# A change to a kernel

A Trainium2 kernel in raw Bass. Each change is traced through the code before it is run; then its result is given, and at the end why.

## The inputs

The reference program's inputs, by name, type and shape:

~~~text
L0_attn_x: float32 [8, 512, 128]
L0_attn_W_q: float32 [128, 128]
L0_attn_W_dkv: float32 [128, 32]
L0_attn_W_uk: float32 [32, 128]
L0_attn_W_uv: float32 [32, 128]
L0_attn_W_o: float32 [128, 128]
L0_attn_ln_gamma: float32 [32]
L0_attn_ln_beta: float32 [32]
L0_ffn_router_weight: float32 [32, 128]
L0_ffn_router_bias: float32 [32]
L0_ffn_gate_w: float32 [32, 64, 128]
L0_ffn_up_w: float32 [32, 64, 128]
L0_ffn_down_w: float32 [32, 128, 64]
L0_ffn_shared_gate_w: float32 [128, 128]
L0_ffn_shared_up_w: float32 [128, 128]
L0_ffn_shared_down_w: float32 [128, 128]
L1_attn_w_ln1: float32 [128]
L1_attn_w_ln2: float32 [128]
L1_attn_W_qkvz: float32 [128, 3072]
L1_attn_W_ba: float32 [128, 16]
L1_attn_conv_w: float32 [2048, 4]
L1_attn_dt_bias: float32 [8]
L1_attn_A_log: float32 [8]
L1_attn_gate_norm_w: float32 [128]
L1_attn_W_out: float32 [1024, 128]
L1_attn_W_router: float32 [128, 8]
L1_attn_W_gate_e: float32 [8, 128, 64]
L1_attn_W_up_e: float32 [8, 128, 64]
L1_attn_W_down_e: float32 [8, 64, 128]
L1_ffn_w_router: float32 [128, 8]
L1_ffn_w1: float32 [8, 128, 512]
L1_ffn_b1: float32 [8, 512]
L1_ffn_w2: float32 [8, 512, 128]
L1_ffn_b2: float32 [8, 128]
~~~

## The kernel

This version passes the check below. Parts that the changes do not touch are left out, as marked.

~~~python
from contextlib import ExitStack
import numpy as np
import concourse.bass as bass
from concourse import mybir
F32 = mybir.dt.float32
BF16 = mybir.dt.bfloat16
ALU = mybir.AluOpType
ACT = mybir.ActivationFunctionType
AX = mybir.AxisListType.X
P = 128
LOOPS = 8
B, S, D = 8, 512, 128
NT = S // P
NH, HD = 16, 8
# ... lines 15 to 19 left out
HK, HV = 4, 8
NQKV = 2 * HK + HV
E1, I1 = 8, 64
PR1 = E1 * I1 // P
EF, IF = 8, 512
FC = IF // P
# ... lines 26 to 59 left out
    def at(self, b, n):
        return self.sem, b * self.per + (n + self.base)
# ... lines 62 to 69 left out
def schedule_l0():
    order, n = [("gu", 0), ("route",)], 0
# ... lines 72 to 82 left out
    order += [("pv", NQ - 1), ("nd",), ("attn_out",)]
    return order
# ... lines 85 to 100 stand in the diff
        last = c - 1
        order += [("sw", c), ("so1", c)] + steps(c, 3) + ([("nrm1", last)] if c else []) + [("kt", c)] + steps(c, 4)
# ... lines 103 to 120 stand in the diff
    x_v = x_in.rearrange("b (t p) d -> b p t d", p=P)
    out_v = out.rearrange("b (t p) d -> b p t d", p=P)
    mid_v = mid.rearrange("b (t p) d -> b p t d", p=P)
    with ExitStack() as ctx:
# ... lines 125 to 133 left out
        W = {n: sb("w_" + n, shape, dt) for n, (shape, dt) in WEIGHTS.items() if n not in FIRST}
        bank = [ctx.enter_context(nc.psum_tensor(f"bank{i}", [P, 512], F32)) for i in range(8)]
# ... lines 136 to 140 left out
        at = [0]
        def cut(shape, dt=F32, parts=P):
# ... lines 143 to 157 left out
        wring = sb("wring", [P, 2, FC * P + FC * D])
# ... lines 159 to 164 left out
        top2 = sb("top2", [P, NT, 8])
        tmp36 = sb("tmp36", [P, NT, E0 + 4])
        pad8 = sb("pad8", [P, NT, EF + 6])
        neg_a = sb("neg_a", [P, HV])
# ... lines 169 to 188 left out
        at[0] = l0_end - 10 * S
# ... lines 190 to 193 left out
        at[0] = 0
        xn1 = cut([NT, D]); zz = cut([NT, D]); xn1T = cut([S]); zT = cut([S])
        ssq = cut([NT]); rz = cut([NT])
        ba = cut([NT, 2 * HV]); aab = cut([NT, HV]); sp = cut([NT, HV]); beta = cut([NT, HV]); gg = cut([NT, HV])
        eG = cut([3, NT, HV])
        lf = cut([NT, EF]); pf = cut([NT, EF]); mrf = cut([NT, EF + 6]); wf = cut([NT, EF]); red4 = cut([NT]); rec4 = cut([NT])
        wfT = cut([S], parts=EF)
        gT = cut([P], parts=NT * HV)
        sse = cut([NT, 8]); rr = cut([NT, 8]); rk2 = cut([NT, HK]); rq2 = cut([NT, HK]); rqs = cut([NT, HK]); rn = cut([NT, HK])
        nlam = cut([NT, HV]); lamD = cut([NT, HV]); ng0 = cut([NT, HV]); so8 = cut([HV]); rc8 = cut([HV])
        XT = cut([NT, HV, P]); NTr = cut([NT, HV, P]); QKD = cut([NT, HV, P])
        qkT = cut([2 * HK, S]); vT = cut([HV, S])
# ... lines 206 to 215 left out
        GH = cut([2, S]); facc = cut([NT, D])
        SQ = vb.rearrange("p (u a) b -> p u (a b)", u=2)
        here = at[0]
        CV = cut([4, S])
        end = at[0]
        at[0] = here
        L64 = [cut([4, P]) for _ in range(2)]
        X = [cut([4 * P]) for _ in range(2)]
        A = [cut([4 * P]) for _ in range(2)]
# ... lines 225 to 240 stand in the diff
            p_gate1 p_up1 p_wb1 a_sg1 v_hid1 p_down1 p_fh a_gh p_fo v_fo v_mid v_link1""".split()
# ... lines 242 to 253 left out
        def _(sp_):
            for n in EARLY:
                sp_.dma_start(W[n][:], weights[n]).then_inc(s["weights_a"].sem, 16)
            sp_.dma_start(x[:, :, :], x_v[0]).then_inc(s["x_in"].sem, 16)
# ... lines 258 to 262 left out
                    sp_.wait_ge(s["g_init"].sem, 3)
# ... lines 264 to 283 left out
            sp_.dma_start(x1[:, :, :], mid_v[0]).then_inc(s["d_x1"].sem, 16)
            with sp_.Fori(0, LOOPS) as b:
                def expert(e):
                    sp_.wait_ge(*s["p_fo"].at(b, FC * max(e - 1, 0)))
                    sp_.dma_start(wring[:, e % 2, :], w_last[e]).then_inc(*s[f"d_w{e % 2}"].up16)
                def blocks(t, k, pairs):
                    return [(t[BS * k:BS * k + BS, 2 * c0:2 * c0 + 2 * n, :, BS * k:BS * k + BS].rearrange("j c h i -> j (c h) i"),
                             (2 * c0 * HV * NB + k) * BS * BS, 2 * n * HV) for c0, n in pairs]
                def scratch_blocks(scr, offset, count):
                    return bass.AP(tensor=scr.tensor, offset=offset, ap=[[BS, BS], [NB * BS * BS, count], [1, BS]])
                expert(0)
                expert(1)
                sp_.wait_ge(*s["v_gT"].at(b, 1))
                sp_.dma_start(scrg, gT).then_inc(*s["d_gs"].up16)
                sp_.wait_ge(*s["d_gs"].at(b, 16))
# ... lines 299 to 305 stand in the diff
                        for src, offset, count in blocks(NTr, k, [(pair, 1)]):
# ... lines 307 to 321 stand in the diff
                sp_.wait_ge(*s["out_ready"].at(b, 1))
                sp_.dma_start(out_v[bass.ds(b, 1)].rearrange("a p t d -> p (a t) d"), facc).then_inc(*s["out_dma"].up16)
            sp_.wait_ge(*s["out_dma"].at(LOOPS, 0))
            sp_.wait_ge(*s["d_x1"].at(LOOPS, 16))
        @block.tensor
        def _(pe):
            mm = nc.tensor.matmul
            pe.wait_ge(s["weights_a"].sem, 16 * len(EARLY))
            pe.wait_ge(s["setup_v"].sem, 2)
            with pe.Fori(0, LOOPS) as b:
                met = {}
                def need(name, n):
                    if met.get(name, 0) < n:
                        pe.wait_ge(*s[name].at(b, n))
                        met[name] = n
                def after(name, n, i):
                    need(name, n)
                    return bank[i]
                def tr(dst, src, k=P):
                    return nc.tensor.transpose(dst, src, W["ident"][0:k, 0:k])
# ... lines 342 to 382 left out
                        pe.wait_ge(s["weights_m"].sem, 16 * len(MIDDLE))
# ... lines 384 to 462 left out
            pe.wait_ge(s["weights_b"].sem, 16 * len(LATE))
            pe.wait_ge(*s["v_x1"].at(LOOPS, 0))
            with pe.Fori(0, LOOPS) as b:
                met = {}
                def need(name, n):
                    if met.get(name, 0) < n:
                        pe.wait_ge(*s[name].at(b, n))
                        met[name] = n
                def after(name, n, i):
                    need(name, n)
                    return bank[i]
                def tr(dst, src, k=P):
                    return nc.tensor.transpose(dst, src, W["ident"][0:k, 0:k])
# ... lines 476 to 480 left out
                last.then_inc(*s["p_xn1T"].up)
# ... lines 482 to 488 stand in the diff
                    last = tr(bk[:, t * P:(t + 1) * P], zz[:, t, :])
                last.then_inc(*s["p_zT"].up)
                pe.wait_ge(*s["v_zT"].at(b, 1))
                for t in range(NT):
# ... lines 493 to 521 stand in the diff
                                      start=True, stop=True)
                        last.then_inc(*s["p_ss"].up)
# ... lines 524 to 530 stand in the diff
                            rhs = qkT[:, 2 * i + kh:2 * i + kh + HK + 1:HK, cs]
                            last = mm(bk[:, kh * 2 * P:(kh + 1) * 2 * P], qkT[:, HK + 2 * i + kh, cs], rhs,
                                      start=True, stop=True)
# ... lines 534 to 540 stand in the diff
                def cv(c):
# ... lines 542 to 548 left out
                def inv(c, half, st):
                    a, v, up = f"a_inv{half}", f"v_inv{half}", s[f"p_inv{half}"]
                    a0, v0 = INV_A * c, INV_V * c
                    hs = [4 * half + j for j in range(4)]
                    c4 = [slice(j * P, (j + 1) * P) for j in range(4)]
# ... lines 554 to 561 stand in the diff
                        need("g_L", 2 * c + half + 1)
# ... lines 563 to 592 left out
                def so1(c):
                    if c:
                        for i in range(2):
# ... lines 596 to 598 left out
                                          State[:, 4 * i + 2 * kh:4 * i + 2 * kh + 2, :], start=True, stop=True)
# ... lines 600 to 606 stand in the diff
                def sdl(c):
# ... lines 608 to 634 left out
                def ct(c):
                    for i in range(2):
# ... lines 637 to 643 stand in the diff
                def swo(c):
                    pe.wait_ge(*s["a_ct"].at(b, 2 * c + 2))
                    bk = bank[6]
# ... lines 647 to 678 stand in the diff
                        last = mm(bk[:, t * E1:(t + 1) * E1], hT[:, t * P:(t + 1) * P], W["r1"][:], start=True, stop=True)
                    last.then_inc(*s["p_r1"].up)
                    need("a_ct", 2 * NT)
# ... lines 682 to 687 stand in the diff
                        last = tr(bk[0:E1, t * P:(t + 1) * P], wr[:, t, :])
                    last.then_inc(*s["p_w1T"].up)
                def down1(p):
                    pe.wait_ge(*s["v_hid1"].at(b, 2 * p + 2))
                    for t in range(NT):
                        last = mm(bank[7][:, t * P:(t + 1) * P], HID1[:, p % 2, t * P:(t + 1) * P], W["de1"][:, p, :],
# ... lines 694 to 702 stand in the diff
                    bk = after(*((("v_o", 2 * NT - 1), ("v_h", NT))[p] if p < 2 else ("v_hid1", 2 * p - 2)), 4 + 2 * (p % 2))
# ... lines 704 to 712 stand in the diff
        @block.scalar
        def _(act):
            fn = nc.scalar.activation
# ... lines 716 to 718 left out
            act.wait_ge(s["weights_a"].sem, 16 * len(EARLY))
            fn(neg_a[:, :], W["alog"][:], ACT.Exp).then_inc(s["setup_a"].sem, 1)
            act.wait_ge(s["setup_v"].sem, 2)
            with act.Fori(0, LOOPS) as b:
# ... lines 723 to 729 left out
                act.wait_ge(s["g_init"].sem, 3)
# ... lines 731 to 745 left out
                steps = {"gu": gu, "exp": expo}
                for step in L0:
                    steps.get(step[0], nothing)(*step[1:])
            act.wait_ge(s["weights_b"].sem, 16 * len(LATE))
            act.wait_ge(*s["v_x1"].at(LOOPS, 0))
# ... lines 751 to 784 stand in the diff
                def cz(c):
                    if c == 2:
                        act.wait_ge(*s["d_xs"].at(b, 16))
# ... lines 788 to 791 left out
                def cv(c):
# ... lines 793 to 830 left out
                def ct(c):
                    if c:
                        act.wait_ge(*s["p_wout"].at(b, c))
                    for i in range(2):
                        act.wait_ge(*s["p_ct"].at(b, 2 * c + i + 1))
                        fn(coreT[:, 4 * i:4 * i + 4, :].rearrange("p a b -> p (a b)"), bank[6 + i][:, :], ACT.Copy
                           ).then_inc(*s["a_ct"].up)
                def ffn(f):
# ... lines 839 to 847 stand in the diff
                    act.wait_ge(*s["p_gate1"].at(b, p + 1))
# ... lines 849 to 856 stand in the diff
        def _(pool):
            tt = nc.gpsimd.tensor_tensor
            pool.wait_ge(s["setup_v"].sem, 2)
            def flat(a):
                return a
            nc.gpsimd.memset(V32, 0.0).then_inc(s["g_init"].sem, 1)
            nc.gpsimd.memset(KS, 1.0).then_inc(s["g_init"].sem, 1)
            wait_alone(pool, s["g_init"].sem, 1)
            nc.gpsimd.memset(V32[:, :, :, HD:HD + 1], 1.0).then_inc(s["g_init"].sem, 1)
# ... lines 866 to 870 left out
            pool.wait_ge(s["weights_b"].sem, 16 * len(LATE))
            pool.wait_ge(*s["v_x1"].at(LOOPS, 0))
            with pool.Fori(0, LOOPS) as b:
                pool.wait_ge(*s["v_var1"].at(b, 1))
# ... lines 875 to 881 stand in the diff
                def gam():
                    pool.wait_ge(*s["v_st"].at(b, 1))
                    for i in range(2 * NT):
                        pool.wait_ge(*s["a_gam"].at(b, i + 1))
# ... lines 886 to 888 left out
                def inv(c, half, st):
# ... lines 890 to 898 left out
                def nrm0(c):
                    if c:
                        pool.wait_ge(*s["p_ct"].at(b, 2 * c))
                    for i in range(2):
                        pool.wait_ge(*s["v_o"].at(b, 2 * c + i + 1))
                        part = oo[:, 4 * i:4 * i + 4, :]
                        tt(core[:, 4 * i:4 * i + 4, :], part, part, ALU.mult).then_inc(*s["g_so"].up)
# ... lines 906 to 915 stand in the diff
        def _(dve):
# ... lines 917 to 920 left out
            v.memset(junk[:], 0.0).then_inc(s["setup_v"].sem, 1)
            dve.wait_ge(s["setup_v"].sem, 1)
            dve.wait_ge(s["weights_a"].sem, 16 * len(EARLY))
            dve.wait_ge(s["setup_a"].sem, 1)
# ... lines 925 to 928 left out
            dve.wait_ge(s["setup_v"].sem, 2)
            with dve.Fori(0, LOOPS) as b:
                def link(ins, alone=False):
                    ins.then_inc(*s["v_link"].up)
                    if alone:
                        wait_alone(dve, *s["v_link"].at(b, s["v_link"].n))
                    else:
                        dve.wait_ge(*s["v_link"].at(b, s["v_link"].n))
# ... lines 937 to 955 left out
                def pick(src, k, topk, padded, n, res):
                    for t in range(NT):
                        last = v.max(top[:, t, :], padded[:, t, 0:n])
                    link(last)
                    link(v.tensor_copy(topk[:, :, 0:k], top[:, :, 0:k]), alone=True)
                    for t in range(NT):
                        last = v.match_replace(res[:, t, :], topk[:, t, :], padded[:, t, :], 1.0e30)
                    link(last)
                    link(v.tensor_tensor(res[:, :, 0:n], res[:, :, 0:n], padded[:, :, 0:n], ALU.not_equal))
# ... lines 965 to 988 left out
                v.tensor_scalar(latT, bank[4][0:LAT, :], W["gam"][:, 0:1], W["bet"][:, 0:1], ALU.mult, ALU.add
                                ).then_inc(*s["v_latT"].up)
# ... lines 991 to 1076 left out
            dve.wait_ge(s["weights_b"].sem, 16 * len(LATE))
# ... lines 1078 to 1080 left out
            with dve.Fori(0, LOOPS) as b:
                def link(ins, alone=False):
                    ins.then_inc(*s["v_link1"].up)
                    if alone:
                        wait_alone(dve, *s["v_link1"].at(b, s["v_link1"].n))
                    else:
                        dve.wait_ge(*s["v_link1"].at(b, s["v_link1"].n))
# ... lines 1088 to 1101 left out
                def pick(src, k, topk, padded, n, res):
                    for t in range(NT):
                        last = v.max(top[:, t, :], padded[:, t, 0:n])
                    link(last)
                    link(v.tensor_copy(topk[:, :, 0:k], top[:, :, 0:k]), alone=True)
                    for t in range(NT):
                        last = v.match_replace(res[:, t, :], topk[:, t, :], padded[:, t, :], 1.0e30)
                    link(last)
                    link(v.tensor_tensor(res[:, :, 0:n], res[:, :, 0:n], padded[:, :, 0:n], ALU.not_equal))
                def ms(src, ready):
                    for t in range(NT):
                        last = v.tensor_tensor_reduce(junk[:, t, :], src[:, t, :], src[:, t, :], 1.0, 0.0, ALU.mult, ALU.add,
# ... lines 1114 to 1119 stand in the diff
                for t in range(NT):
# ... lines 1121 to 1123 left out
                ms(xn1, "v_ms1")
# ... lines 1125 to 1130 stand in the diff
                ps = bank[1][:, 0:64].rearrange("p (t n) -> p t n", t=NT)
# ... lines 1132 to 1161 stand in the diff
                                dve.wait_ge(*s["a_cv"].at(b, m + 1))
                            else:
                                dve.wait_ge(*s["v_tap"].at(b, 2 * m0 + 2 * (k - 2) + m - m0 + 1))
                            cv = CV[:, m % 4, :]
                            ins = v.scalar_tensor_tensor(out=cv[:, k:S], in0=bank[2 + m % 4][:, 0:S - k],
# ... lines 1167 to 1183 stand in the diff
                    dve.wait_ge(*s["p_ss"].at(b, 2 * HK))
                    v.tensor_scalar(sse.rearrange("p a b -> p (a b)"), bank[1][:, 0:8 * NT], EPS1, None, ALU.add
                                    ).then_inc(*s["v_sse"].up)
                    dve.wait_ge(*s["v_sse"].at(b, 1))
                    v.reciprocal(rq2, sse[:, :, 0:HK])
                    link(v.reciprocal(rk2, sse[:, :, HK:2 * HK]))
                    b4 = lambda a: a.rearrange("p c (k r) -> p (c k) r", r=2)
                    rk2b = rk2.rearrange("p c k -> p (c k)").unsqueeze(2).broadcast_to((P, NT * HK, 2))
                    v.scalar_tensor_tensor(out=b4(nlam), in0=rk2b, scalar=-1.0, in1=b4(beta), op0=ALU.mult, op1=ALU.mult
                                           ).then_inc(*s["v_st"].up)
# ... lines 1194 to 1200 left out
                    v.tensor_tensor(rn, sse[:, :, HK:2 * HK], rr[:, :, HK:2 * HK], ALU.mult).then_inc(*s["v_st"].up)
# ... lines 1202 to 1282 left out
                            v.tensor_scalar(dst, bank[4 + i][:, :], -1.0, None, ALU.mult).then_inc(*s["v_o"].up)
# ... lines 1284 to 1302 left out
                        last.then_inc(*s["v_core"].up)
# ... lines 1304 to 1340 stand in the diff
                    link(v.tensor_reduce(red4, lf, AX, ALU.add))
# ... lines 1342 to 1348 left out
                def moe1(p):
                    dve.wait_ge(*s["a_sg1"].at(b, p + 1))
                    dve.wait_ge(*s["p_up1"].at(b, p + 1))
                    if p >= 2:
# ... lines 1353 to 1359 stand in the diff
                    v.tensor_tensor(HID1[:, p % 2, :], HDT1[:, p % 2, :], bank[4 + 2 * (p % 2)][:, :], ALU.mult
# ... lines 1361 to 1371 stand in the diff
        for name, g in signals.items():
            sizes[name] = g.n
INV_P, INV_V, INV_A = 6, 3, 4
def constants():
    c = {}
    d = np.arange(P) % HD
    half = HD // 2
    inv = (1.0 / 10000.0 ** (np.arange(half, dtype=np.float32) / half)).astype(np.float32)
# ... lines 1380 to 1442 left out
               nc.dram_tensor("scrx", (P, BS * BS), F32, kind="Internal").ap())
# ... lines 1444 to 1467 left out
~~~

## The check

Each version is built for the chip and then run in the instruction-level simulator with its race detector on. The run must end, and the outputs must be finite and agree with the reference within bounds. A version can fail by a data race, a semaphore race, a deadlock, NaN or inf, wrong values, a read of memory that it has not written, or a refusal by the build. The simulator fills memory that was never written with NaN and refuses most reads of bytes that still belong to an earlier tile. The race detector takes semaphore waits and drains, with what follows from them, as order. Queue order serves between TensorE's matmuls and transposes, except in the row-tile case below; on another engine it does not order a compute instruction's write after an earlier compute instruction's read, whatever the distance. It also counts as data races, when nothing orders them, two engines on one PSUM bank and 32-partition quadrant, reads included; two matmuls from different row tiles of one tiling mode into one bank and quadrant; and two Pool instructions in which different Q7 cores both read or both write the same 16 partitions, the cores being counted from each operand's start partition. A wait on an engine's compute instruction covers its earlier compute instructions. Most reads of SBUF or PSUM bytes last written under another tensor's name are refused, padding included.

## Change 1, to the kernel above

~~~diff
--- before.py
+++ after.py
@@ -85,16 +85,29 @@
 BS = 32
 NB = P // BS
 SUBS = ((0, 6), (6, 12), (12, 20), (20, 31))
+HBANK = (7, 7, 7, 7, 7, 2, 2, 2)
+OBANK = (6, 3, 6, 3, 6, 3, 5, 3)
 def schedule_l1():
-    F = ("ffn",)
-    qkv = lambda m: [("qkv", m)]
-    order = qkv(0) + qkv(2) + qkv(4) + [("ssq", 0)] + qkv(6) + [("ssq", 2)] + qkv(8) + [("ssq", 4)]
-    order += [("scan",), ("ssq", 6), ("stat",), ("gam",)] + qkv(10)
-    order += [("prep", 0), ("prep", 1), ("prep", 2), ("prep", 3), ("stat2",)]
-    order += qkv(12) + qkv(14) + qkv(16) + [("cz", 0), ("cz", 1), ("cv", 0)]
-    for i in range(len(SUBS)):
-        order += [("sub", i)] + [F] * 7
-    order += [("cz", 2), ("cz", 3)] + [F] * 4
+    made = [0, 0]
+    def ffn(n):
+        steps = []
+        for _ in range(n):
+            steps.append(("fh", made[0]))
+            made[0] += 1
+            if made[0] - made[1] > 1:
+                steps.append(("fo", made[1]))
+                made[1] += 1
+        return steps
+    def ffn_rest():
+        made[1] += 1
+        return [("fo", made[1] - 1)]
+    order = [("qkv", 0), ("taps", 0), ("gg",), ("qkv", 2), ("silu", 0), ("gc",), ("taps", 2), ("qkv", 4), ("silu", 2), ("taps", 4), ("ssq", 0)]
+    order += [("qkv", 6), ("silu", 4), ("taps", 6), ("ssq", 2), ("silu", 6), ("scan", 0), ("ssq", 4), ("ssq", 6), ("stat",)]
+    order += [("scan", 1), ("gam",), ("prep", 0), ("prep", 1), ("qkv", 8), ("prep", 2), ("prep", 3), ("rr",), ("qkv", 10)]
+    order += [("taps", 8)] + ffn(2) + [("taps", 10)] + ffn(2) + [("silu", 8), ("qkv", 12), ("taps", 12), ("silu", 10), ("qkv", 14)]
+    order += [("taps", 14), ("silu", 12), ("wfT",), ("silu", 14), ("cz", 0), ("cz", 1), ("stat2",), ("cv", 0), ("sub", 0)]
+    order += ffn(5) + [("sub", 1), ("facc", 0)] + ffn(4) + [("sub", 2), ("facc", 1)] + ffn(3) + [("sub", 3), ("facc", 2)]
+    order += ffn(1) + [("cz", 2), ("cz", 3)] + ffn(3) + [("facc", 3)] + ffn_rest() + [("facc", 4)]
     steps = lambda c, *sts: [("inv", c, half, st) for st in sts for half in range(2)] if c < NT else []
     order += steps(0, 0, 1, 2)
     for c in range(NT):
@@ -103,18 +116,10 @@
         order += ([("nrm2", last), ("ct", last)] if c else []) + steps(c, 5) + ([("swo", last)] if c else [])
         order += [("sdl", c)] + steps(c + 1, 0, 1) + [("ss", c), ("so2", c)] + steps(c + 1, 2)
         order += ([("cv", c + 1)] if c < NT - 1 else []) + [("nrm0", c)]
-    order += [("nrm1", NT - 1), ("nrm2", NT - 1), ("ct", NT - 1), ("swo", NT - 1)]
-    order += [("ffn_last",), ("hidden",)]
+    order += ffn(4) + [("nrm1", NT - 1), ("nrm2", NT - 1)] + ffn(1) + [("ct", NT - 1), ("facc", 5)] + ffn(1) + [("swo", NT - 1), ("h1",)] + ffn(3)
+    order += [("h2",), ("facc", 6), ("h3",)] + ffn(1) + [("h4",)] + ffn(2) + ffn_rest() + [("h5",), ("facc", 7)]
     order += [("moe1", p) for p in range(PR1)] + [("moe1_last",)]
-    f = 0
-    for i, step in enumerate(order):
-        if step == F:
-            order[i] = ("ffn", f)
-            f += 1
-    assert f == EF * FC, f
-    at = next(i for i, step in enumerate(order) if step[0] == "inv")
-    order.remove(("ffn_last",))
-    order.insert(at, ("ffn_last",))
+    assert made == [EF * FC, EF * FC], made
     return order
 def build(nc, x_in, w_last, out, weights, scratch, per, sizes):
     scrq, scrk, scrm, mid, scrg, scrn, scrx = scratch
@@ -225,16 +230,16 @@
         core = junk
         l1_end = max(end, at[0])
         assert max(l0_end, l1_end) <= ARENA, (l0_end, l1_end)
-        hT, hbuf = xn1T, zz
+        hT, hbuf = qkT[:, 0, :], zz
         SG1, HDT1, HID1 = CV, coreT.rearrange("p (u a) b -> p u (a b)", u=2), GH
         wr = lf; wt1 = wfT
-        names = """x_in d_mid d_x1 d_w0 d_w1 d_gs d_gr d_n d_blk d_xs d_xt a_xr g_init weights_a weights_m weights_b setup_v setup_a out_ready out_dma
+        names = """x_in d_mid d_x1 d_w0 d_w1 d_gs d_gr d_n d_blk d_xs d_xt d_xu a_xr g_init weights_a weights_m weights_b setup_v setup_a out_ready out_dma
             v_link v_var g_rstd v_xn p_xnT a_xnT p_q p_lat v_q v_k v_lat p_latT v_latT p_k p_v a_v
             v_lvar g_lrstd a_lexp v_lsfc v_w0 p_w0T v_w96 v_qs3 v_ks3 d_scrq d_scrk d_q d_k
             p_gate p_up p_wb a_sg v_t v_hid p_down p_max v_max v_nm p_mT v_nm3 d_scrm d_m
             p_score a_p p_o v_os p_nd v_att p_acc v_x1""".split()
         late_names = """v_var1 g_rstd1 v_xn1 v_ms1 g_rz v_z p_xn1T a_xn1T p_zT v_zT p_ba a_eb v_ab a_eab a_sp v_g p_gc a_eG v_gT
-            v_lm a_fe v_wf p_wfT v_wfT p_qkv a_cv v_tap v_cv a_qkv a_sq p_ss v_sse g_rr v_st v_scan a_gam g_gam p_kk v_prep
+            p_rf v_lm a_fe v_wf p_wfT v_wfT p_qkv a_cv v_tap v_cv a_qkv a_sq p_ss v_sse g_rr v_st v_scan a_gam g_gam p_kk v_prep
             v_sub p_z a_sz p_vt a_vb p_inv0 p_inv1 v_inv0 v_inv1 a_inv0 a_inv1 g_L
             p_w v_R p_o1 a_o1 p_kt v_kd p_dl a_u p_o2 v_o p_s v_S g_so v_so v_sr g_rc v_core p_ct a_ct p_wout
             v_h v_ms2 g_rz2 v_h2 p_hT v_hT p_r1 v_lm1 a_fe1 v_w1r p_w1T v_w96b
@@ -299,7 +304,6 @@
                 for c in range(NT):
                     part = bass.AP(tensor=scrg.tensor, offset=c * HV * P, ap=[[0, P], [1, HV * P]])
                     sp_.dma_start(Gam[:, 2 * c:2 * c + 2, :].rearrange("p a b -> p (a b)"), part).then_inc(*s["d_gr"].up16)
-                expert(2)
                 for pair in range(2):
                     sp_.wait_ge(*s["v_prep"].at(b, 4 * pair + 4))
                     for k in range(NB):
@@ -307,15 +311,19 @@
                             sp_.dma_start(scratch_blocks(scrn, offset, count), src).then_inc(*s["d_n"].up16)
                 sp_.wait_ge(*s["d_n"].at(b, 2 * NB * 16))
                 sp_.dma_start(M.rearrange("p a b -> p (a b)"), scrn).then_inc(*s["d_blk"].up16)
-                for e in range(3, 7):
+                for e in range(2, 5):
                     expert(e)
                 sp_.wait_ge(*s["v_sub"].at(b, 1))
                 sp_.dma_start(scrx, Xs.rearrange("p a b -> p (a b)")).then_inc(*s["d_xs"].up16)
                 sp_.wait_ge(*s["d_xs"].at(b, 16))
                 for k in range(NB):
-                    for dst, offset, count in blocks(XT, k, [(0, 2)]):
+                    for dst, offset, count in blocks(XT, k, [(0, 1)]):
                         sp_.dma_start(dst, scratch_blocks(scrx, offset, count)).then_inc(*s["d_xt"].up16)
-                expert(7)
+                for k in range(NB):
+                    for dst, offset, count in blocks(XT, k, [(1, 1)]):
+                        sp_.dma_start(dst, scratch_blocks(scrx, offset, count)).then_inc(*s["d_xu"].up16)
+                for e in range(5, EF):
+                    expert(e)
                 sp_.wait_ge(*s["v_mid"].at(b, 1))
                 sp_.dma_start(x1[:, :, :], mid_v[bass.ds((b + 1) % LOOPS, 1)].rearrange("a p t d -> p (a t) d")
                               ).then_inc(*s["d_x1"].up16)
@@ -482,7 +490,8 @@
                 pe.wait_ge(*s["a_xn1T"].at(b, 1))
                 small = bank[1]
                 for t in range(NT):
-                    mm(small[:, 64 + t * EF:64 + (t + 1) * EF], xn1T[:, t * P:(t + 1) * P], W["rf"][:], start=True, stop=True)
+                    last = mm(bank[5][:, t * EF:(t + 1) * EF], xn1T[:, t * P:(t + 1) * P], W["rf"][:], start=True, stop=True)
+                last.then_inc(*s["p_rf"].up)
                 bk = bank[2]
                 for t in range(NT):
                     pe.wait_ge(*s["v_z"].at(b, t + 1))
@@ -493,29 +502,30 @@
                     last = mm(small[:, t * 16:(t + 1) * 16], zT[:, t * P:(t + 1) * P], W["Wba"][:], start=True, stop=True)
                 last.then_inc(*s["p_ba"].up)
                 def qkv(m0):
-                    for m in (m0, m0 + 1) if m0 < NQKV else ():
+                    for m in (m0, m0 + 1):
+                        if m == 3:
+                            need("v_lm", 1)
                         bk = after("v_cv", m - 3, 2 + m % 4) if m >= 4 else bank[2 + m % 4]
                         mm(bk[:, :], W["Wqkvz"][:, m * P:(m + 1) * P], zT, start=True, stop=True
                            ).then_inc(*s["p_qkv"].up)
-                    if m0 == 4:
-                        pe.wait_ge(*s["v_g"].at(b, 1))
-                        bk = bank[0]
-                        g2 = gg.rearrange("p a b -> p (a b)")
-                        mm(bk[:, 0:32], W["upto"][:], g2, start=True, stop=True)
-                        mm(bk[:, 32:64], W["after"][:], g2, start=True, stop=True)
-                        mm(bk[:, 64:96], W["ones"][:], g2, start=True, stop=True)
-                        tr(bk[0:32, 128:256], g2).then_inc(*s["p_gc"].up)
-                    if m0 == 8:
-                        pe.wait_ge(*s["v_wf"].at(b, 1))
-                        need("a_eG", 1)
-                        bk = after("v_gT", 1, 0)
-                        for t in range(NT):
-                            last = tr(bk[0:EF, t * P:(t + 1) * P], wf[:, t, :])
-                        last.then_inc(*s["p_wfT"].up)
+                def gc():
+                    pe.wait_ge(*s["v_g"].at(b, 1))
+                    bk = bank[0]
+                    g2 = gg.rearrange("p a b -> p (a b)")
+                    mm(bk[:, 0:32], W["upto"][:], g2, start=True, stop=True)
+                    mm(bk[:, 32:64], W["after"][:], g2, start=True, stop=True)
+                    mm(bk[:, 64:96], W["ones"][:], g2, start=True, stop=True)
+                    tr(bk[0:32, 128:256], g2).then_inc(*s["p_gc"].up)
+                def wfT_():
+                    pe.wait_ge(*s["v_wf"].at(b, 1))
+                    bk = after("v_prep", 2 * NT, 0)
+                    for t in range(NT):
+                        last = tr(bk[0:EF, t * P:(t + 1) * P], wf[:, t, :])
+                    last.then_inc(*s["p_wfT"].up)
                 def ssq(m0):
                     for m in (m0, m0 + 1):
                         if m == 0:
-                            need("v_lm", 1)
+                            need("v_ab", 1)
                         pe.wait_ge(*s["a_sq"].at(b, m + 1))
                         for c in range(NT):
                             last = mm(bank[1][:, c * 8 + m:c * 8 + m + 1], SQ[:, m % 2, c * P:(c + 1) * P], W["ones"][:, 0:1],
@@ -524,7 +534,7 @@
                 def prep(c):
                     cs = slice(c * P, (c + 1) * P)
                     for i in range(2):
-                        bk = after(*(("v_prep", 2 * c - 1 + i) if c else (("v_wfT", 1), ("v_sse", 1))[i]), i)
+                        bk = after(*(("v_prep", 2 * c - 1 + i) if c else (("a_eG", 1), ("v_sse", 1))[i]), i)
                         if c == 0 and i == 0:
                             need("a_qkv", 2 * HK)
                         for kh in range(2):
@@ -534,7 +544,7 @@
                         last.then_inc(*s["p_kk"].up)
                 def cz(c):
                     for i in range(2):
-                        bk = after(*(("a_sz", 2 * c - 1 + i) if c else ("v_prep", 2 * NT - 1 + i)), i)
+                        bk = after(*(("a_sz", 2 * c - 1 + i) if c else (("v_wfT", 1), ("v_prep", 2 * NT))[i]), i)
                         w = (NQKV + 4 * i) * P
                         mm(bk[:, :], zT[:, c * P:(c + 1) * P], W["Wqkvz"][:, w:w + 4 * P], start=True, stop=True
                            ).then_inc(*s["p_z"].up)
@@ -554,8 +564,8 @@
                     q4 = [slice(j * 64, (j + 1) * 64) for j in range(4)]
                     bk = bank[2 + half]
                     if st == 0:
-                        need("d_xt", 16 * NB)
-                        need(*((v, v0) if c else ("v_cv", NQKV - 3 + half)))
+                        need("d_xt" if c < 2 else "d_xu", 16 * NB)
+                        need(*((v, v0) if c else (("v_cv", NQKV), ("v_fo", 16))[half]))
                         for j, h in enumerate(hs):
                             last = tr(bk[:, c4[j]], XT[:, c, h, :])
                     elif st == 1:
@@ -600,7 +610,7 @@
                             last.then_inc(*s["p_o1"].up)
                 def kt(c):
                     if c < NT - 1:
-                        bk = after(*(("a_gh", EF * FC), ("v_kd", 2), ("a_ct", 2))[c], 7)
+                        bk = after(*(("a_gh", 20), ("v_kd", 2), ("a_ct", 2))[c], 7)
                         for h in range(HK):
                             last = tr(bk[:, h * P:(h + 1) * P], qkT[:, HK + h, c * P:(c + 1) * P])
                         last.then_inc(*s["p_kt"].up)
@@ -637,7 +647,7 @@
                         pe.wait_ge(*s["v_core"].at(b, 2 * c + i + 1))
                         if i:
                             need("v_kd", 2 * min(c + 2, NT - 1))
-                        bk = bank[7] if i else after(*(("v_h", c) if c else ("v_fo", 4 * EF)), 6)
+                        bk = bank[7] if i else after(*(("v_h", c) if c else ("v_fo", 20)), 6)
                         for j in range(4):
                             last = tr(bk[:, j * P:(j + 1) * P], core[:, 4 * i + j, :])
                         last.then_inc(*s["p_ct"].up)
@@ -647,32 +657,34 @@
                     for h in range(HV):
                         last = mm(bk[:, 0:P], coreT[:, h, :], W["Wout"][:, h, :], start=(h == 0), stop=(h == HV - 1))
                     last.then_inc(*s["p_wout"].up)
+                def ffn_hid(f):
+                    e, k = f // FC, f % FC
+                    if f == 20:
+                        need("v_inv0", INV_V * NT)
+                    elif f:
+                        need("a_gh", f)
+                    if k == 0:
+                        pe.wait_ge(*s[f"d_w{e % 2}"].at(b, 16 * (e // 2 + 1)))
+                    mm(bank[HBANK[e]][:, :], wring[:, e % 2, k * P:(k + 1) * P], xn1T, start=True, stop=True
+                       ).then_inc(*s["p_fh"].up)
                 def ffn_out(f):
                     e, k = f // FC, f % FC
                     pe.wait_ge(*s["a_gh"].at(b, f + 1))
-                    if k == 0:
-                        if e:
-                            need("v_fo", 4 * e)
-                    for t in range(NT):
-                        last = mm(bank[6][:, t * P:(t + 1) * P], GH[:, f % 2, t * P:(t + 1) * P],
+                    if k == 0 and e:
+                        need(*{1: ("v_cv", NQKV), 5: ("v_inv1", INV_V * NT), 6: ("v_o", 2 * NT), 7: ("v_fo", 24)
+                               }.get(e, ("v_fo", 4 * (e - 1))))
+                    for t in range(NT):
+                        last = mm(bank[OBANK[e]][:, t * P:(t + 1) * P], GH[:, f % 2, t * P:(t + 1) * P],
                                   wring[:, e % 2, FC * P + k * D:FC * P + (k + 1) * D],
                                   start=(k == 0 and t == 0), stop=(k == FC - 1), skip_group_check=True)
                     last.then_inc(*s["p_fo"].up)
-                def ffn(f):
-                    bk = after("a_gh", f, 7) if f else bank[7]
-                    e, k = f // FC, f % FC
-                    if k == 0:
-                        pe.wait_ge(*s[f"d_w{e % 2}"].at(b, 16 * (e // 2 + 1)))
-                    mm(bk[:, :], wring[:, e % 2, k * P:(k + 1) * P], xn1T, start=True, stop=True
-                       ).then_inc(*s["p_fh"].up)
-                    if f:
-                        ffn_out(f - 1)
-                def hidden():
+                def h2():
                     bk = after("a_u", 2 * NT - 1, 0)
                     for t in range(NT):
                         pe.wait_ge(*s["v_h2"].at(b, t + 1))
                         last = tr(bk[:, t * P:(t + 1) * P], hbuf[:, t, :])
                     last.then_inc(*s["p_hT"].up)
+                def h4():
                     pe.wait_ge(*s["v_hT"].at(b, 1))
                     bk = after("a_u", 2 * NT, 1)
                     for t in range(NT):
@@ -682,6 +694,7 @@
                     for t in range(NT):
                         mm(bank[7][:, t * P:(t + 1) * P], wfT[:, t * P:(t + 1) * P], W["b2"][:], start=(t == 0),
                            stop=False, skip_group_check=True)
+                def h5():
                     pe.wait_ge(*s["v_w1r"].at(b, 1))
                     bk = after("v_hT", 1, 0)
                     for t in range(NT):
@@ -694,9 +707,9 @@
                                   start=False, stop=(p == PR1 - 1), skip_group_check=True)
                     last.then_inc(*s["p_down1"].up)
                 def moe1(p):
-                    bk = after(*((("v_lm1", 1), ("v_inv0", INV_V * NT))[p] if p < 2 else ("a_sg1", p - 1)), 1 + p % 2)
+                    bk = after(*((("v_lm1", 1), ("a_gh", EF * FC))[p] if p < 2 else ("a_sg1", p - 1)), 1 + p % 2)
                     mm(bk[:, :], W["ge1"][:, p, :], hT, start=True, stop=True).then_inc(*s["p_gate1"].up)
-                    bk = after(*((("v_inv1", INV_V * NT), ("v_o", 2 * NT))[p] if p < 2 else ("v_hid1", 2 * p - 3)), 3 + 2 * (p % 2))
+                    bk = after(*((("v_fo", 28), ("v_fo", 32))[p] if p < 2 else ("v_hid1", 2 * p - 3)), 5 - 2 * (p % 2))
                     mm(bk[:, :], W["ue1"][:, p, :], hT, start=True, stop=True).then_inc(*s["p_up1"].up)
                     if p == 0:
                         pe.wait_ge(*s["v_w96b"].at(b, 1))
@@ -704,9 +717,9 @@
                     mm(bk[:, :], W["sel1"][:, p, :], W96b[:, :], start=True, stop=True).then_inc(*s["p_wb1"].up)
                     if p:
                         down1(p - 1)
-                steps = {"qkv": qkv, "ssq": ssq, "prep": prep, "cz": cz, "cv": cv, "inv": inv, "ffn": ffn, "sw": sw, "kt": kt, "ct": ct,
-                         "ffn_last": lambda: ffn_out(EF * FC - 1),
-                         "so1": so1, "sdl": sdl, "so2": so2, "ss": ss, "swo": swo, "hidden": hidden, "moe1": moe1,
+                steps = {"qkv": qkv, "ssq": ssq, "prep": prep, "cz": cz, "cv": cv, "inv": inv, "fh": ffn_hid, "fo": ffn_out, "sw": sw, "kt": kt, "ct": ct,
+                         "so1": so1, "sdl": sdl, "so2": so2, "ss": ss, "swo": swo, "h2": h2, "h4": h4, "h5": h5, "moe1": moe1,
+                         "gc": gc, "wfT": wfT_,
                          "moe1_last": lambda: down1(PR1 - 1)}
                 for step in L1:
                     steps.get(step[0], nothing)(*step[1:])
@@ -751,34 +764,34 @@
             with act.Fori(0, LOOPS) as b:
                 act.wait_ge(*s["p_xn1T"].at(b, 1))
                 fn(xn1T, bank[0][:, :], ACT.Copy).then_inc(*s["a_xn1T"].up)
+                act.wait_ge(*s["v_lm"].at(b, 1))
+                fn(lf, lf, ACT.Exp).then_inc(*s["a_fe"].up)
                 act.wait_ge(*s["p_ba"].at(b, 1))
                 fn(ba, bank[1][:, 0:64].rearrange("p (t n) -> p t n", t=NT), ACT.Exp, scale=-1.0).then_inc(*s["a_eb"].up)
                 act.wait_ge(*s["v_ab"].at(b, 1))
                 fn(sp, sp, ACT.Exp, scale=-1.0).then_inc(*s["a_eab"].up)
-                act.wait_ge(*s["v_lm"].at(b, 1))
-                fn(lf, lf, ACT.Exp).then_inc(*s["a_fe"].up)
                 act.wait_ge(*s["a_eab"].at(b, 1))
                 fn(sp, sp, ACT.Ln, bias=1.0).then_inc(*s["a_sp"].up)
                 def qkv(m0):
-                    for m in (m0, m0 + 1) if m0 < NQKV else ():
+                    for m in (m0, m0 + 1):
                         act.wait_ge(*s["p_qkv"].at(b, m + 1))
                         if m >= 4:
                             act.wait_ge(*s["a_qkv"].at(b, m - 3))
                         fn(CV[:, m % 4, :], bank[2 + m % 4][:, :], ACT.Copy, scale=W["convw"][:, m, 3:4]
                            ).then_inc(*s["a_cv"].up)
-                    for m in (m0 - 2, m0 - 1) if m0 else ():
+                def silu(m0):
+                    for m in (m0, m0 + 1):
                         act.wait_ge(*s["v_cv"].at(b, m + 1))
                         dst = qkT[:, m, :] if m < 2 * HK else vT[:, m - 2 * HK, :]
                         fn(dst, CV[:, m % 4, :], ACT.Silu).then_inc(*s["a_qkv"].up)
-                    for m in (m0 - 2, m0 - 1) if 2 <= m0 <= 2 * HK else ():
+                    for m in (m0, m0 + 1) if m0 < 2 * HK else ():
                         act.wait_ge(*s["a_qkv"].at(b, m + 1))
                         if m >= 2:
                             act.wait_ge(*s["p_ss"].at(b, m - 1))
                         fn(SQ[:, m % 2, :], qkT[:, m, :], ACT.Square).then_inc(*s["a_sq"].up)
-                    if m0 == 4:
-                        act.wait_ge(*s["v_gT"].at(b, 1))
-                        fn(eG.rearrange("p a b c -> p (a b c)"), bank[0][:, 0:96], ACT.Exp).then_inc(*s["a_eG"].up)
                 def gam():
+                    act.wait_ge(*s["v_gT"].at(b, 1))
+                    fn(eG.rearrange("p a b c -> p (a b c)"), bank[0][:, 0:96], ACT.Exp).then_inc(*s["a_eG"].up)
                     for i in range(2 * NT):
                         act.wait_ge(*s["v_scan"].at(b, i + 1))
                         fn(Gam[:, i, :], Gam[:, i, :], ACT.Exp).then_inc(*s["a_gam"].up)
@@ -839,9 +852,9 @@
                     act.wait_ge(*s["p_fh"].at(b, f + 1))
                     if f >= 2:
                         act.wait_ge(*s["p_fo"].at(b, f - 1))
-                    fn(GH[:, f % 2, :], bank[7][:, :], ACT.Gelu_apprx_tanh, bias=W["b1"][:, f:f + 1]
+                    fn(GH[:, f % 2, :], bank[HBANK[f // FC]][:, :], ACT.Gelu_apprx_tanh, bias=W["b1"][:, f:f + 1]
                        ).then_inc(*s["a_gh"].up)
-                def hidden():
+                def h4():
                     act.wait_ge(*s["v_lm1"].at(b, 1))
                     fn(lf, lf, ACT.Exp).then_inc(*s["a_fe1"].up)
                 def moe1(p):
@@ -849,8 +862,8 @@
                     if p >= 2:
                         act.wait_ge(*s["v_hid1"].at(b, 2 * (p - 2) + 1))
                     fn(SG1[:, p % 2, :], bank[1 + p % 2][:, :], ACT.Silu).then_inc(*s["a_sg1"].up)
-                steps = {"qkv": qkv, "gam": gam, "cz": cz, "cv": cv, "inv": inv, "so1": so1, "sdl": sdl,
-                         "ct": ct, "ffn": ffn, "hidden": hidden, "moe1": moe1}
+                steps = {"qkv": qkv, "silu": silu, "gam": gam, "cz": cz, "cv": cv, "inv": inv, "so1": so1, "sdl": sdl,
+                         "ct": ct, "fh": ffn, "h4": h4, "moe1": moe1}
                 for step in L1:
                     steps.get(step[0], nothing)(*step[1:])
         @block.gpsimd
@@ -875,7 +888,7 @@
                 tt(rstd[:, :], var4[:, :], nhalf[:, 0:NT], ALU.pow).then_inc(*s["g_rstd1"].up)
                 pool.wait_ge(*s["v_ms1"].at(b, 1))
                 tt(rz, ssq, nhalf[:, 0:NT], ALU.pow).then_inc(*s["g_rz"].up)
-                def stat():
+                def rr_():
                     pool.wait_ge(*s["v_sse"].at(b, 1))
                     tt(rr.rearrange("p a b -> p (a b)"), sse.rearrange("p a b -> p (a b)"), nhalf[:, 0:32], ALU.pow
                        ).then_inc(*s["g_rr"].up)
@@ -906,10 +919,10 @@
                 def nrm1(c):
                     pool.wait_ge(*s["v_sr"].at(b, c + 1))
                     tt(rc8, so8, nhalf[:, 0:8], ALU.pow).then_inc(*s["g_rc"].up)
-                def hidden():
+                def h1():
                     pool.wait_ge(*s["v_ms2"].at(b, 1))
                     tt(rz, ssq, nhalf[:, 0:NT], ALU.pow).then_inc(*s["g_rz2"].up)
-                steps = {"stat": stat, "gam": gam, "inv": inv, "nrm0": nrm0, "nrm1": nrm1, "hidden": hidden}
+                steps = {"rr": rr_, "gam": gam, "inv": inv, "nrm0": nrm0, "nrm1": nrm1, "h1": h1}
                 for step in L1:
                     steps.get(step[0], nothing)(*step[1:])
         @block.vector
@@ -1114,6 +1127,16 @@
                                                       ssq[:, t:t + 1])
                     link(last)
                     v.tensor_scalar(ssq, ssq, 1.0 / D, EPS1, ALU.mult, ALU.add).then_inc(*s[ready].up)
+                def softmax_shift(ps, src_ready, ready):
+                    link(v.tensor_reduce(red4, ps, AX, ALU.max))
+                    v.tensor_tensor(lf, ps, red4.unsqueeze(2).broadcast_to((P, NT, EF)), ALU.subtract
+                                    ).then_inc(*s[ready].up)
+                def softmax_end():
+                    link(v.tensor_reduce(red4, lf, AX, ALU.add))
+                    link(v.reciprocal(rec4, red4))
+                    link(v.tensor_tensor(pad8[:, :, 0:EF], lf, rec4.unsqueeze(2).broadcast_to((P, NT, EF)), ALU.mult),
+                         alone=True)
+                    pick(None, 2, top2, pad8, EF, mrf)
                 dve.wait_ge(*s["d_x1"].at(b, 16))
                 norm_stats(x1, stats, mv, var4[:, :], EPS0).then_inc(*s["v_var1"].up)
                 dve.wait_ge(*s["g_rstd1"].at(b, 1))
@@ -1125,6 +1148,8 @@
                 dve.wait_ge(*s["g_rz"].at(b, 1))
                 for t in range(NT):
                     v.tensor_scalar(zz[:, t, :], xn1[:, t, :], rz[:, t:t + 1], None, ALU.mult).then_inc(*s["v_z"].up)
+                dve.wait_ge(*s["p_rf"].at(b, 1))
+                softmax_shift(bank[5][:, 0:NT * EF].rearrange("p (t n) -> p t n", t=NT), None, "v_lm")
                 dve.wait_ge(*s["p_zT"].at(b, 1))
                 v.tensor_scalar(zT, bank[2][:, :], W["ln1"][:, 0:1], None, ALU.mult).then_inc(*s["v_zT"].up)
                 dve.wait_ge(*s["a_eb"].at(b, 1))
@@ -1132,30 +1157,24 @@
                 link(v.tensor_tensor(aab, ps[:, :, HV:2 * HV], W["dtb"][:].unsqueeze(1).broadcast_to((P, NT, HV)), ALU.add))
                 link(v.tensor_scalar(sp, aab, -1.0, None, ALU.mult))
                 v.tensor_tensor(sp, sp, aab, ALU.max).then_inc(*s["v_ab"].up)
-                def softmax_shift(ps, src_ready, ready):
-                    link(v.tensor_reduce(red4, ps, AX, ALU.max))
-                    v.tensor_tensor(lf, ps, red4.unsqueeze(2).broadcast_to((P, NT, EF)), ALU.subtract
-                                    ).then_inc(*s[ready].up)
-                def softmax_end():
-                    link(v.tensor_reduce(red4, lf, AX, ALU.add))
-                    link(v.reciprocal(rec4, red4))
-                    link(v.tensor_tensor(pad8[:, :, 0:EF], lf, rec4.unsqueeze(2).broadcast_to((P, NT, EF)), ALU.mult),
-                         alone=True)
-                    pick(None, 2, top2, pad8, EF, mrf)
-                softmax_shift(bank[1][:, 64:96].rearrange("p (t n) -> p t n", t=NT), None, "v_lm")
                 link(v.tensor_scalar(beta, ba[:, :, 0:HV], 1.0, None, ALU.add))
                 v.reciprocal(beta, beta)
-                link(v.tensor_scalar(aab, aab, 0.0, None, ALU.max))
-                dve.wait_ge(*s["a_sp"].at(b, 1))
-                link(v.tensor_tensor(aab, aab, sp, ALU.add))
-                v.tensor_tensor(gg, aab, neg_a[:, :].unsqueeze(1).broadcast_to((P, NT, HV)), ALU.mult
-                                ).then_inc(*s["v_g"].up)
+                v.tensor_scalar(aab, aab, 0.0, None, ALU.max)
                 dve.wait_ge(*s["a_fe"].at(b, 1))
                 softmax_end()
                 v.tensor_tensor(wf, pad8[:, :, 0:EF], mrf[:, :, 0:EF], ALU.mult).then_inc(*s["v_wf"].up)
-                def qkv(m0):
-                    if m0 == NQKV:
-                        return
+                def gc():
+                    dve.wait_ge(*s["a_sp"].at(b, 1))
+                    link(v.tensor_tensor(aab, aab, sp, ALU.add))
+                    v.tensor_tensor(gg, aab, neg_a[:, :].unsqueeze(1).broadcast_to((P, NT, HV)), ALU.mult
+                                    ).then_inc(*s["v_g"].up)
+                def gcT():
+                    dve.wait_ge(*s["p_gc"].at(b, 1))
+                    v.tensor_copy(gT[:, 1:P], bank[0][0:NT * HV, 129:256]).then_inc(*s["v_gT"].up)
+                def wfT_():
+                    dve.wait_ge(*s["p_wfT"].at(b, 1))
+                    v.tensor_copy(wfT, bank[0][0:EF, :]).then_inc(*s["v_wfT"].up)
+                def taps(m0):
                     for k in (1, 2, 3):
                         for m in (m0, m0 + 1):
                             if k == 1:
@@ -1167,17 +1186,11 @@
                                                          scalar=W["convw"][:, m, 3 - k:4 - k], in1=cv[:, k:S],
                                                          op0=ALU.mult, op1=ALU.add)
                             ins.then_inc(*(s["v_tap"] if k < 3 else s["v_cv"]).up)
-                    if m0 == 4:
-                        dve.wait_ge(*s["p_gc"].at(b, 1))
-                        v.tensor_copy(gT[:, 1:P], bank[0][0:NT * HV, 129:256]).then_inc(*s["v_gT"].up)
-                    if m0 == 8:
-                        dve.wait_ge(*s["p_wfT"].at(b, 1))
-                        v.tensor_copy(wfT, bank[0][0:EF, :]).then_inc(*s["v_wfT"].up)
                 pairs = lambda a: a.unsqueeze(2).broadcast_to((P, HK, 2))
                 v8 = lambda a: a.rearrange("p (k r) -> p k r", r=2)
-                def scan():
+                def scan(half):
                     dve.wait_ge(*s["d_gr"].at(b, 16 * NT))
-                    for i in range(2 * NT):
+                    for i in range(NT * half, NT * half + NT):
                         v.tensor_tensor_scan(Gam[:, i, :], Gam[:, i, :], W["floor"][:], 0.0, ALU.add, ALU.max
                                              ).then_inc(*s["v_scan"].up)
                 def stat():
@@ -1304,37 +1317,36 @@
                 def swo(c):
                     dve.wait_ge(*s["p_wout"].at(b, c + 1))
                     v.tensor_tensor(zz[:, c, :], xn1[:, c, :], bank[6][:, 0:P], ALU.add).then_inc(*s["v_h"].up)
-                def ffn(f):
-                    e = f // FC - 1
-                    if f % FC or f == 0:
-                        return
-                    dve.wait_ge(*s["p_fo"].at(b, f))
-                    for t in range(NT):
-                        ps = bank[6][:, t * P:(t + 1) * P]
+                def accumulate(e):
+                    dve.wait_ge(*s["p_fo"].at(b, FC * e + FC))
+                    dve.wait_ge(*(s["v_fo"].at(b, 4 * e) if e else s["out_dma"].at(b, 0)))
+                    if e > 5:
+                        dve.wait_ge(*s["v_mid"].at(b, 1))
+                    for t in range(NT):
+                        ps = bank[OBANK[e]][:, t * P:(t + 1) * P]
                         if e == 0:
-                            if t == 0:
-                                dve.wait_ge(*s["out_dma"].at(b, 0))
                             v.tensor_scalar(facc[:, t, :], ps, wf[:, t, 0:1], None, ALU.mult).then_inc(*s["v_fo"].up)
                         else:
-                            if t == 0:
-                                dve.wait_ge(*s["v_fo"].at(b, 4 * e))
                             v.scalar_tensor_tensor(out=facc[:, t, :], in0=ps, scalar=wf[:, t, e:e + 1],
                                                    in1=facc[:, t, :], op0=ALU.mult, op1=ALU.add).then_inc(*s["v_fo"].up)
-                def hidden():
+                def h1():
                     dve.wait_ge(*s["v_h"].at(b, NT))
-                    dve.wait_ge(*s["v_fo"].at(b, 4 * EF))
                     link(v.tensor_tensor(x1[:, :, :], x1[:, :, :], zz, ALU.add))
+                    dve.wait_ge(*s["v_fo"].at(b, 24))
                     v.tensor_tensor(facc, facc, x1[:, :, :], ALU.add).then_inc(*s["v_mid"].up)
-                    dve.wait_ge(*s["v_mid"].at(b, 1))
                     dve.wait_ge(*s["p_ct"].at(b, 2 * NT))
                     ms(zz, "v_ms2")
+                def h2():
                     dve.wait_ge(*s["g_rz2"].at(b, 1))
                     for t in range(NT):
                         v.tensor_scalar(hbuf[:, t, :], zz[:, t, :], rz[:, t:t + 1], None, ALU.mult).then_inc(*s["v_h2"].up)
+                def h3():
                     dve.wait_ge(*s["p_hT"].at(b, 1))
                     v.tensor_scalar(hT, bank[0][:, :], W["ln2"][:, 0:1], None, ALU.mult).then_inc(*s["v_hT"].up)
+                def h4():
                     dve.wait_ge(*s["p_r1"].at(b, 1))
                     softmax_shift(bank[1][:, 0:NT * E1].rearrange("p (t n) -> p t n", t=NT), None, "v_lm1")
+                def h5():
                     dve.wait_ge(*s["a_fe1"].at(b, 1))
                     softmax_end()
                     link(v.tensor_tensor(lf, pad8[:, :, 0:EF], mrf[:, :, 0:EF], ALU.mult))
@@ -1353,7 +1365,7 @@
                         dve.wait_ge(*s["p_down1"].at(b, p - 1))
                     if p >= 2:
                         dve.wait_ge(*s["v_hid1"].at(b, 2 * (p - 1)))
-                    v.tensor_tensor(HDT1[:, p % 2, :], SG1[:, p % 2, :], bank[3 + 2 * (p % 2)][:, :], ALU.mult
+                    v.tensor_tensor(HDT1[:, p % 2, :], SG1[:, p % 2, :], bank[5 - 2 * (p % 2)][:, :], ALU.mult
                                     ).then_inc(*s["v_hid1"].up)
                     dve.wait_ge(*s["v_hid1"].at(b, 2 * p + 1))
                     dve.wait_ge(*s["p_wb1"].at(b, p + 1))
@@ -1361,11 +1373,12 @@
                                     ).then_inc(*s["v_hid1"].up)
                 def moe1_last():
                     dve.wait_ge(*s["p_down1"].at(b, PR1))
+                    dve.wait_ge(*s["v_fo"].at(b, 4 * EF))
                     v.tensor_tensor(facc, facc, bank[7][:, :].rearrange("p (t d) -> p t d", t=NT), ALU.add
                                     ).then_inc(*s["out_ready"].up)
-                steps = {"qkv": qkv, "scan": scan, "stat": stat, "stat2": stat2, "prep": prep, "sub": sub, "inv": inv, "sw": sw, "kt": kt,
-                         "ss": ss, "so2": so2, "nrm1": nrm1, "nrm2": nrm2, "swo": swo, "ffn": ffn,
-                         "ffn_last": lambda: ffn(EF * FC), "hidden": hidden, "moe1": moe1,
+                steps = {"taps": taps, "gg": gc, "gc": gcT, "wfT": wfT_, "scan": scan, "stat": stat, "stat2": stat2, "prep": prep,
+                         "sub": sub, "inv": inv, "sw": sw, "kt": kt, "ss": ss, "so2": so2, "nrm1": nrm1, "nrm2": nrm2, "swo": swo,
+                         "facc": accumulate, "h1": h1, "h2": h2, "h3": h3, "h4": h4, "h5": h5, "moe1": moe1,
                          "moe1_last": moe1_last}
                 for step in L1:
                     steps.get(step[0], nothing)(*step[1:])
~~~

### Trace

1. Hunks in order.
 - `HBANK`/`OBANK` and a new order: `fh`/`fo` split, silu, taps, gc, wfT, rr, facc and h1 to h5 as separate steps.
 - The tail order is changed and the assert becomes `made == [32, 32]`.
 - `hT` becomes `qkT[:, 0, :]`.
 - Signals `d_xu` and `p_rf` are added.
 - SP: experts are regrouped and the XT reload is split over `d_xt`/`d_xu`.
 - PE: the rf logits move to bank 5; the waits of ssq, prep, cz, inv, kt, ct, fh, fo and moe1 change.
 - ACT: silu is split off and eG moves into `gam`.
 - Pool: the rr pow moves behind gam.
 - DVE: softmax, gg, gT, wfT, scan halves, accumulate, h1 to h5 and moe1 banks change.

2. Expert counts. Before the chunk loop `ffn` gets 2+2+5+4+3+1+3 = 20, then `ffn_rest` gives fo19: made = [20, 20]. The tail has 4+1+1+3+1+2 = 12 and a last `ffn_rest`, so 32 and 32. The assert holds. After the reset fh20 comes alone, then fh21, fo20.

3. Front end. rf writes bank 5 and raises `p_rf`. DVE reads it in a reduce (linked) and a subtract that raises `v_lm`. m = 3 also writes bank 5, and `if m == 3: need("v_lm", 1)` holds it. Bank 1 now holds only the ba columns. ACT reads them first (`a_eb`), DVE afterwards, and `need("v_ab", 1)` covers both before ssq writes. No two engines meet in these banks.

4. DVE without the old links: `v.tensor_scalar(aab, aab, 0.0, None, ALU.max)` has no increment. Could `aab + sp` read it early? `softmax_end` begins with a linked reduce, issued after the max, and a wait on it covers the earlier instruction. The max overwrites aab, which the `v_ab` instruction read; the beta link stands between them. `red4` is reused only after `a_fe`, which follows `v_lm`.

5. Does the qkv pipeline cycle? ACT qkv(4) needs `a_qkv` 1 and 2, silu 0 precedes. qkv(8) needs 5 and 6 from silu 4. qkv(10) needs 7 and 8 from silu 6. qkv(12) needs 9 and 10 from silu 8, and qkv(14) needs silu 10. PE m = 12 needs `v_cv` 9 from taps 8. SQ for m = 4 waits `p_ss` 3, raised by ssq 2, whose inputs come from silu 2. For m = 6 it waits `p_ss` 5, from ssq 4, fed by silu 4. All run forward.

6. Bank 0: gc writes it; DVE copies gT, then ACT in `gam` waits `v_gT` and reads columns 0:96. prep(0) takes bank 0 at `a_eG` 1 and bank 1 at `v_sse`. wfT takes bank 0 at `v_prep` 8; cz(0) takes bank 0 at `v_wfT` 1 and bank 1 at `v_prep` 8. Each wait covers the last reader.

7. Could rr behind gam stop DVE? Pool gam needs `v_st` 1 and all `a_gam`, which need scan(1), which follows `stat` on DVE. Were the `g_rr` wait inside `stat`, this would be a cycle. The printed lines of `stat` up to the first `v_st` use no rr; `rn` with rr follows left-out lines, and stat2 stands behind rr in the order. The border is not printed, so no fault can be claimed.

8. Expert banks early. fo0 to fo3 use bank 6, last read by DVE in the previous trip's moe1, ahead of the DVE signals PE has since awaited. fo4 uses bank 3 at `v_cv` 16; m = 13 was its last tenant. fo8 (bank 6) needs `v_fo` 4; facc 0 stands after sub 1, before fo8. fo12 needs 8, with facc 1 before it. fo16 needs 12, with facc 2 before it. facc 3 needs `p_fo` 16, and fo15 is issued. facc 4 needs 20, and fo19 is issued. `start` is true once per expert, and no other group opens in that bank meanwhile.

9. Bank 7 for hidden values: each fh waits `a_gh` f. kt(0) takes it at `a_gh` 20, the end of e = 4. inv half 1 takes bank 3 at `v_fo` 16, after facc 3. ct(0) takes bank 6 at `v_fo` 20, after facc 4.

10. Late experts. fh20 takes bank 2 at `v_inv0` 12 and fo20 bank 3 at `v_inv1` 12. fo24 takes bank 5 at `v_o` 8. fo28 returns to bank 3 at `v_fo` 24. facc 5 sees fo23 before ct(3), facc 6 sees fo27, and facc 7 sees fo31. Bank 7 holds the b2 group from h4 on; `HBANK` is 2 there, so nothing clears its bits. moe1: bank 5 at `v_fo` 28, bank 3 at 32, bank 2 at `a_gh` 32, and DVE reads `bank[5 - 2 * (p % 2)]`, the same banks.

11. GH: ACT fh f waits `p_fo` f-1, so fo(f-2) has read the slot. HID1 shares GH; its first write follows `p_wb1` 1, issued after fo31.

12. facc memory: h1 waits `v_fo` 24 and raises `v_mid`; facc 6 has `e > 5` and waits it. `moe1_last` waits `v_fo` 32. The output DMA follows `out_ready`, and the next facc 0 waits `out_dma`.

13. `hT` on qkT head 0: DVE writes it after `p_hT`, behind all PE uses of q. The next silu 0 waits `v_cv`, raised after DVE passed `p_down1` for the last pair, so PE has finished reading hT. xn1T stays intact for fh31; PE itself rewrites the source of its next copy later. wfT is read by b2 before `p_w1T`; wf is not the buffer of h5, which prints lf.

14. SP. expert e waits `p_fo` 4(e-1), which frees slot e%2. expert(4) waits 12, reached by fo11 before sub 2 with no use of `d_xs`. fh8 waits expert 2, behind the M load, which depends only on preps. expert(5) comes after the XT reload, and fh20 is far later. No cycle.

15. XT split: (0,1) gives chunks 0:2, offset k·1024, count 16. (1,1) gives chunks 2:4, offset (64+k)·1024, count 16. Each makes NB = 4 DMAs, 64 counts, matching `16 * NB`. PE picks `d_xu` for c of 2 or more. Pool's inv lines are left out, so a direct XT read there cannot be judged.

16. Tail order. DVE h1 needs `v_h` 4, swo precedes. Pool h1 answers `v_ms2`. PE h2 needs `v_h2`, with DVE h2 before facc 6. ACT h4 precedes fh30; PE h4 precedes it too. `v_ms2` follows `p_ct` 8, so junk over core is safe.

17. Weighing: no printed line yields a fault. Left open are the place of the `g_rr` wait and Pool's part of inv. The riskiest new access is fo4 to fo15 alternating banks 3 and 6 ahead of inv half 1, closed by `("v_cv", NQKV)`, `4 * (e - 1)` and `("v_fo", 16)`. The forecast is a pass.

Verdict before the run: it passes the check (chance of passing: 77 in 100).

### Result

The version passed the check. It also gave the right result on a Trainium2 chip.

## Why change 1 passed

A near version deadlocked:

~~~text
DeadlockException: Deadlock detected!
simulate(): machine quiescent with 42 timeline(s) still parked — deadlock:
  core 0 I-2378: parked on SemWait { wait: SyncWait { sync_type: semaphore, id: 203, ant_name: Some("v_hT"), wait_mode: sem_ge_reg, wait_value: None, wait_reg: Some("PE_tmp_2375") }, receive_overhead_ns: 29 }
  core 0 I-3513: parked on SemWait { wait: SyncWait { sync_type: semaphore, id: 205, ant_name: Some("v_lm1"), wait_mode: sem_ge_reg, wait_value: None, wait_reg: Some("Activation_tmp_3510") }, receive_overhead_ns: 8 }
[cut]
~~~

From that version to this one:

~~~diff
--- before.py
+++ after.py
@@ -231,5 +231,5 @@
         l1_end = max(end, at[0])
         assert max(l0_end, l1_end) <= ARENA, (l0_end, l1_end)
-        hT, hbuf = xn1T, zz
+        hT, hbuf = qkT[:, 0, :], zz
         SG1, HDT1, HID1 = CV, coreT.rearrange("p (u a) b -> p u (a b)", u=2), GH
         wr = lf; wt1 = wfT
@@ -1343,5 +1343,4 @@
                 def h3():
                     dve.wait_ge(*s["p_hT"].at(b, 1))
-                    dve.wait_ge(*s["p_fh"].at(b, EF * FC))
                     v.tensor_scalar(hT, bank[0][:, :], W["ln2"][:, 0:1], None, ALU.mult).then_inc(*s["v_hT"].up)
                 def h4():
~~~

The easiest place to break is the second-layer hidden state, because it is now made while the last expert steps are still to come. Recounted from `schedule_l1`, `h2` and `h3` stand after `fh` 28, then come `fh` 29, `fo` 28, `h4`, and only then `fh` 30 and 31; `fh` 29, 30 and 31 read `xn1T`. The line `hT, hbuf = qkT[:, 0, :], zz` puts `hT` elsewhere, so those reads keep their data. The q head it overwrites is last used by TensorE before the `h2` transposes, and `h3` waits for `p_hT`; a wait on an engine's compute instruction covers its earlier compute instructions.

The near version kept `hT` on `xn1T` and therefore needed `dve.wait_ge(*s["p_fh"].at(b, EF * FC))`, that is 32. TensorE in `h4` waits for `v_hT` with only 30 hidden matmuls issued, so `p_fh` cannot reach 32. The message shows two of the 42 parked timelines: I-2378 on `v_hT` with a PE register, and I-3513 on `v_lm1` with an Activation register, which is downstream. The DVE wait is likely in the cut part. The rule comes from the code: an in-order queue cannot raise a signal that stands behind its own wait. `hT` on `xn1T` without the wait was not run; the code makes it a write unordered with the read of `fh` 29, while `fh` 30 and 31, behind the wait for `v_hT`, would read the overwritten data.

The trace in hindsight. The forecast was right. Step 13 decided it ("xn1T stays intact for fh31"), with step 16 placing `h4` before `fh` 30. Neither says that a wait on all 32 hidden matmuls there would deadlock.

Step 9 is false in "each fh waits `a_gh` f": `ffn_hid` gives f = 0 no such wait. (f = 20 waits for `v_inv0` instead, but it uses bank 2, and step 10 says so.) Bank 7 is safe for f = 0 because its last reader, the previous trip's `moe1_last`, precedes this trip's DVE signals that TensorE has awaited.

Steps 7 and 15 rested on left-out lines. The simulator pass settles both there: no cycle through `g_rr`, and no fault from Pool's `inv`. The chip run gave the right result.

To carry over. When a step is moved ahead of remaining work on an in-order engine, count how many increments that engine has issued before its own wait. Then check that no other engine's wait on the path needs more, and that the moved write's buffer has no later readers.
